# Selection table loaded and staged inside the projection phase; attention probabilities in three step buffers, with the value matmuls issued two steps at a time

A Trainium2 kernel in raw Bass, reviewed for correctness before it was run.

## The reference

~~~python
import numpy as np
import jax
import jax.numpy as jnp
def _softmax(x, axis=-1):
    return jax.nn.softmax(x, axis=axis)
def _gelu(x):
    return jax.nn.gelu(x, approximate=True)
def _silu(x):
    return jax.nn.silu(x)
def _sigmoid(x):
    return jax.nn.sigmoid(x)
def _layernorm(x, axis=-1, eps=1e-05):
    m = jnp.mean(x, axis=axis, keepdims=True)
    v = jnp.var(x, axis=axis, keepdims=True)
    return (x - m) / jnp.sqrt(v + eps)
def _scatter_add(tgt, idx, src, axis=0):
    return tgt.at[idx].add(src)
def _segment_sum(src, seg, n):
    return jax.ops.segment_sum(src, seg, n)
kernel_name = 'mk_macaron_d1_jaxref_r8_64c3c9'
def setup_inputs(seed: int=0):
    np.random.seed(seed)
    _w = jnp.asarray
    def _L0_attn_setup():
        import jax, jax.numpy as jnp
        import numpy as np
        import math
        DIM = 128
        HEADS = 16
        DIM_K = DIM // HEADS
        SEQ = 256
        def _rope_tables(seq_len, dim):
            pos = jnp.arange(seq_len, dtype=jnp.float32)[:, None]
            freqs = jnp.exp(jnp.arange(0, dim, 2, dtype=jnp.float32) * (-math.log(10000.0) / dim))
            ang = pos * freqs
            return (jnp.cos(ang), jnp.sin(ang))
        def _apply_rope(x, cos, sin):
            even = x[..., ::2]
            odd = x[..., 1::2]
            return jnp.concatenate([even * cos - odd * sin, even * sin + odd * cos], axis=-1)
        key = jax.random.key(seed)
        ks = jax.random.split(key, 6)
        B, S, D = (2, SEQ, DIM)
        scale = 1.0 / math.sqrt(D)
        return {'x': jax.random.normal(ks[0], (B, S, D), dtype=jnp.float32), 'wq': jax.random.normal(ks[1], (D, D), dtype=jnp.float32) * scale, 'wk': jax.random.normal(ks[2], (D, D), dtype=jnp.float32) * scale, 'wv': jax.random.normal(ks[3], (D, D), dtype=jnp.float32) * scale, 'wo_w': jax.random.normal(ks[4], (D, D), dtype=jnp.float32) * scale, 'wo_b': jax.random.normal(ks[5], (D,), dtype=jnp.float32) * 0.01}
    _L0_attn_in = _L0_attn_setup()
    def _L0_ffn_setup():
        import jax, jax.numpy as jnp
        import numpy as np
        E = 16
        K = 4
        B, S, H, I = (4, 128, 128, 256)
        key = jax.random.key(seed)
        k0, k1, k2, k3 = jax.random.split(key, 4)
        scale = 0.02
        return {'hidden_states': jax.random.normal(k0, (B, S, H), jnp.float32), 'router_w': jax.random.normal(k1, (H, E), jnp.float32) * scale, 'router_b': jnp.zeros((E,), jnp.float32), 'w1': jax.random.normal(k2, (E, H, I), jnp.float32) * scale, 'b1': jnp.zeros((E, I), jnp.float32), 'w2': jax.random.normal(k3, (E, I, H), jnp.float32) * scale, 'b2': jnp.zeros((E, H), jnp.float32)}
    _L0_ffn_in = _L0_ffn_setup()
    _d = {'L0_attn_x': _L0_attn_in['x'], 'L0_attn_wq': _L0_attn_in['wq'], 'L0_attn_wk': _L0_attn_in['wk'], 'L0_attn_wv': _L0_attn_in['wv'], 'L0_attn_wo_w': _L0_attn_in['wo_w'], 'L0_attn_wo_b': _L0_attn_in['wo_b'], 'L0_ffn_router_w': _L0_ffn_in['router_w'], 'L0_ffn_router_b': _L0_ffn_in['router_b'], 'L0_ffn_w1': _L0_ffn_in['w1'], 'L0_ffn_b1': _L0_ffn_in['b1'], 'L0_ffn_w2': _L0_ffn_in['w2'], 'L0_ffn_b2': _L0_ffn_in['b2']}
    _x0 = _d['L0_attn_x']
    _d['L0_attn_x'] = jax.random.normal(jax.random.fold_in(jax.random.key(seed), 1), (1, 2048, 128), dtype=_x0.dtype)
    del _x0
    return _d
def reference(L0_attn_x, L0_attn_wq, L0_attn_wk, L0_attn_wv, L0_attn_wo_w, L0_attn_wo_b, L0_ffn_router_w, L0_ffn_router_b, L0_ffn_w1, L0_ffn_b1, L0_ffn_w2, L0_ffn_b2):
    def _L0_attn_ref(x, wq, wk, wv, wo_w, wo_b):
        import jax, jax.numpy as jnp
        import numpy as np
        import math
        DIM = 128
        HEADS = 16
        DIM_K = DIM // HEADS
        SEQ = 256
        def _rope_tables(seq_len, dim):
            pos = jnp.arange(seq_len, dtype=jnp.float32)[:, None]
            freqs = jnp.exp(jnp.arange(0, dim, 2, dtype=jnp.float32) * (-math.log(10000.0) / dim))
            ang = pos * freqs
            return (jnp.cos(ang), jnp.sin(ang))
        def _apply_rope(x, cos, sin):
            even = x[..., ::2]
            odd = x[..., 1::2]
            return jnp.concatenate([even * cos - odd * sin, even * sin + odd * cos], axis=-1)
        B, S, D = x.shape
        cos, sin = _rope_tables(S, D)
        Q = _apply_rope(jnp.einsum('bsd,ed->bse', x, wq), cos, sin)
        K = _apply_rope(jnp.einsum('bsd,ed->bse', x, wk), cos, sin)
        V = jnp.einsum('bsd,ed->bse', x, wv)
        Q = Q.reshape(B, S, HEADS, DIM_K).transpose(0, 2, 1, 3)
        K = K.reshape(B, S, HEADS, DIM_K).transpose(0, 2, 1, 3)
        V = V.reshape(B, S, HEADS, DIM_K).transpose(0, 2, 1, 3)
        scores = jnp.einsum('bhqd,bhkd->bhqk', Q, K) / math.sqrt(DIM_K)
        weights = jax.nn.softmax(scores, axis=-1)
        out = jnp.einsum('bhqk,bhkd->bhqd', weights, V)
        out = out.transpose(0, 2, 1, 3).reshape(B, S, D)
        return jnp.einsum('bsd,ed->bse', out, wo_w) + wo_b
    def _L0_ffn_ref(hidden_states, router_w, router_b, w1, b1, w2, b2):
        import jax, jax.numpy as jnp
        import numpy as np
        E = 16
        K = 4
        B, S, H, I = (4, 128, 128, 256)
        b, s, h = hidden_states.shape
        logits = hidden_states @ router_w + router_b
        probs = jax.nn.softmax(logits, axis=-1)
        topw, topi = jax.lax.top_k(probs, K)
        topw = topw / jnp.sum(topw, axis=-1, keepdims=True)
        combine = jnp.sum(jax.nn.one_hot(topi, E, dtype=hidden_states.dtype) * topw[..., None], axis=2)
        x = hidden_states.reshape(b * s, h)
        c = combine.reshape(b * s, E)
        def body(acc, expert):
            w1e, b1e, w2e, b2e, ce = expert
            hmid = jax.nn.gelu(x @ w1e + b1e, approximate=False)
            return (acc + (hmid @ w2e + b2e) * ce[:, None], None)
        out, _ = jax.lax.scan(body, jnp.zeros_like(x), (w1, b1, w2, b2, c.T))
        return out.reshape(b, s, h)
    x = L0_attn_x
    x = x + 0.5 * _L0_ffn_ref(_layernorm(x, axis=-1), L0_ffn_router_w, L0_ffn_router_b, L0_ffn_w1, L0_ffn_b1, L0_ffn_w2, L0_ffn_b2)
    x = x + _L0_attn_ref(_layernorm(x, axis=-1), L0_attn_wq, L0_attn_wk, L0_attn_wv, L0_attn_wo_w, L0_attn_wo_b)
    x = x + 0.5 * _L0_ffn_ref(_layernorm(x, axis=-1), L0_ffn_router_w, L0_ffn_router_b, L0_ffn_w1, L0_ffn_b1, L0_ffn_w2, L0_ffn_b2)
    return x
_drawn_inputs = setup_inputs
def setup_inputs(seed=0):
    import zlib
    import numpy as np
    out = dict(_drawn_inputs(seed))
    spreads = {'L0_ffn_router_b': (0.0, 0.1), 'L0_ffn_b1': (0.0, 0.8), 'L0_ffn_b2': (0.0, 0.1)}
    factors = {'L0_attn_wo_b': 4.698, 'L0_ffn_w1': 2.998, 'L0_ffn_w2': 2.694}
    for name, (base, spread) in spreads.items():
        noise = np.random.default_rng([zlib.crc32(name.encode()), seed]).standard_normal(out[name].shape)
        drawn = base * np.exp(spread * noise) if base else spread * noise
        out[name] = jnp.asarray(drawn.astype(out[name].dtype))
    for name, factor in factors.items():
        out[name] = (out[name] * factor).astype(out[name].dtype)
    return out
~~~

## The kernel before

This version passed the check below.

Parts that the change does not touch are left out, as marked.

~~~python
from contextlib import ExitStack
import concourse.bass as bass
from concourse import mybir
F32 = mybir.dt.float32
F32R = mybir.dt.float32r
ALU = mybir.AluOpType
ACT = mybir.ActivationFunctionType
AX_X = mybir.AxisListType.X
P = 128
SEQ = 2048
DIM = 128
NT = SEQ // P
BLK = 512
NB = SEQ // BLK
TPB = BLK // P
E = 16
TOPK = 4
INNER = 256
HALVES = INNER // P
UNITS = E * HALVES
TURN = 10
HEADS = 16
DK = DIM // HEADS
HG = 4
NG = HEADS // HG
QUAD = 32
ROW_M = 3 * DK
VW = DK + 1
EPS = 1e-5
SCALE = DK ** -0.5
# ... lines 31 to 51 left out
def block_tiles(tok, b):
    return tok[:, b * TPB:(b + 1) * TPB, :] if isinstance(b, int) else tok[:, bass.ds(b * TPB, TPB), :]
def block_stats(nc, chain, x_tok, st, mv, b):
    for t in range(b * TPB, (b + 1) * TPB):
        last = nc.vector.bn_stats(st[:, t, :], x_tok[:, t, :])
# ... lines 57 to 59 left out
    chain.link(last)
def inverse_deviation(nc, dve, chain, mv, var, small, sem_var, sem_sqrt):
    nc.vector.tensor_scalar(var[:], mv[:, :, 1], EPS, None, ALU.add).then_inc(sem_var, 1)
    dve.wait_ge(sem_sqrt, 1)
    chain.link(nc.vector.reciprocal(small[:, 1, :], small[:, 0, :]))
# ... lines 65 to 67 left out
    chain.link(nc.vector.tensor_tensor(small[:, 4, :], small[:, 2, :], small[:, 1, :], ALU.mult))
def normalize_block(nc, x_tok, mv, small, h_tok, b, sem_h):
    for t in range(b * TPB, (b + 1) * TPB):
        last = nc.vector.tensor_scalar(h_tok[:, t, :], x_tok[:, t, :], mv[:, t, 0:1], small[:, 4, t:t + 1],
# ... lines 72 to 77 left out
def ffn_phase(nc, nm, dram, consts, x_tok, st, mv, weights, first, ahead=None):
    w1h, w1l, w2h, w2l, b2h, b2l, rw2 = weights
    ident, identr, onehot, b1, rb = (consts[n] for n in ("ident", "identr", "onehot", "b1", "rb"))
    with ExitStack() as ctx:
        def sb(name, shape, dt=F32):
            return ctx.enter_context(nc.sbuf_tensor(nm + name, shape, dt))
        def pb(name, shape):
            return ctx.enter_context(nc.psum_tensor(nm + name + "_ps", shape, F32))
        def sem(name):
            return ctx.enter_context(nc.semaphore(nm + name))
# ... lines 88 to 110 left out
        CH = 1024
        NCH = E * INNER // CH
        if first:
            w1f, w2f = sb("w1f", [P, E * INNER]), sb("w2f", [P, E * INNER])
            b2f, rwf = sb("b2f", [P, DIM]), sb("rwf", [P, E])
            s_x = [sem(f"x{b}") for b in range(NB)]
            s_small = sem("small_in")
            s_w = [[sem(f"w{m + 1}_{c}") for c in range(NCH)] for m in range(2)]
            s_hi, s_small_lo = sem("weights_hi"), sem("small_lo")
            s_wlo, s_rw, s_ahead = sem("weights_lo"), sem("router_zeros"), sem("loaded_ahead")
            wqk, wv, sel = ahead
            onehot_in = yl[0:2 * E, :]
            sel_in = w1f[:, 0:4 * NG * P].rearrange("p (f c) -> p f c", f=4)
            s_tables, s_onehot, s_hi_last = sem("tables"), sem("onehot_loaded"), sem("weights_hi_last_chunk")
        s_out = sem("out")
        s_dve, s_act = sem("dve_chain"), sem("act_chain")
        s_var, s_sqrt, s_h = sem("var"), sem("sqrt"), sem("h_tok")
        s_tp, s_hh, s_hl = sem("h_transposed"), sem("hh"), sem("hl")
        s_lg, s_lm, s_ex, s_c2 = sem("logits"), sem("logits_less_max"), sem("exp"), sem("c2")
        s_ctp, s_c2T = sem("c2_transposed"), sem("c2T")
        s_mid, s_gelu, s_cb, s_gc = sem("mid"), sem("gelu"), sem("cb"), sem("gc")
        s_ghi, s_glo, s_down, s_acc = sem("gh"), sem("gl"), sem("down"), sem("acc_copied")
# ... lines 133 to 135 left out
        SLOTS = 4
        block = ctx.enter_context(nc.Block())
        @block.sync
        def _(sp):
            if first:
                xv = dram["x"].rearrange("(t p) d -> p t d", p=P)
                for b in range(NB):
                    sp.dma_start(x_tok[:, b * TPB:(b + 1) * TPB, :], xv[:, b * TPB:(b + 1) * TPB, :]).then_inc(s_x[b], 16)
                epc = CH // INNER
                for c in range(NCH):
                    sp.dma_start(w1f[:, c * CH:(c + 1) * CH].rearrange("p (e i) -> p e i", i=INNER),
                                 dram["w1"][c * epc:(c + 1) * epc].rearrange("e p i -> p e i")).then_inc(s_w[0][c], 16)
                    sp.dma_start(w2f[:, c * CH:(c + 1) * CH].rearrange("p (e t h) -> p e t h", t=HALVES, h=DIM),
                                 dram["w2"][c * epc:(c + 1) * epc].rearrange("e (t p) h -> p e t h", p=P)).then_inc(s_w[1][c], 16)
                for dst, src in ((wqk[:], "wqk"), (wv[:], "wv"), (sel_in, "sel")):
                    sp.wait_ge(s_wlo, 2 * NCH)
                    sp.dma_start(dst, dram[src]).then_inc(s_ahead, 16)
                sp.wait_ge(s_ahead, 16 * 3)
            else:
                ov = dram["out"].rearrange("(t p) d -> p t d", p=P)
                for b in range(NB):
                    sp.wait_ge(s_xn, b + 1)
                    sp.dma_start(ov[:, b * TPB:(b + 1) * TPB, :], x_tok[:, b * TPB:(b + 1) * TPB, :]).then_inc(s_out, 16)
                sp.wait_ge(s_out, 16 * NB)
        @block.gpsimd
        def _(pool):
            if first:
                nc.gpsimd.memset(f32(onehot[:]), 0.0).then_inc(s_onehot, 1)
                pool.wait_ge(s_small, 16 * 5)
                pool.wait_ge(s_onehot, 16 + 1)
                nc.gpsimd.tensor_copy(onehot[0:2 * E, :], onehot_in).then_inc(s_tables, 1)
                nc.gpsimd.tensor_copy(identr[:], ident[:]).then_inc(s_tables, 1)
            nc.gpsimd.memset(f32(c2[:]), 0.0).then_inc(s_init, 1)
            nc.gpsimd.memset(first_e[:], 1.0).then_inc(s_init, 1)
            if first:
                for c in range(NCH):
                    for m, (dst, src, hi) in enumerate(((w1l, w1f, w1h), (w2l, w2f, w2h))):
                        s = slice(c * CH, (c + 1) * CH)
                        if c == NCH - 1:
                            pool.wait_ge(s_w[m][c], 16)
                            nc.gpsimd.tensor_copy(hi[:, s], src[:, s]).then_inc(s_hi_last, 1)
                            pool.wait_ge(s_hi_last, m + 1)
                        else:
                            pool.wait_ge(s_hi, 2 + 2 * c + m + 1)
                        nc.gpsimd.tensor_tensor(dst[:, s], src[:, s], f32(hi[:, s]), ALU.subtract).then_inc(s_wlo, 1)
                pool.wait_ge(s_ahead, 16 * 3)
                nc.gpsimd.tensor_copy(sel[:], sel_in).then_inc(s_tables, 1)
        @block.scalar
        def _(act):
            if first:
                for dst, src in ((ident[:], "ident"), (b1[:], "b1"), (rb[:], "rb"), (b2f[:], "b2"), (rwf[:], "rw")):
                    act.dma_start(dst, dram[src]).then_inc(s_small, 16)
                act.dma_start(onehot_in, dram["onehot"]).then_inc(s_onehot, 16)
                act.wait_ge(s_small, 16 * 5)
                act.wait_ge(s_rw, 1)
                for dst, src in ((rw2[:, 0:E], rwf[:]), (b2h[:], b2f[:])):
                    nc.scalar.copy(dst, src).then_inc(s_hi, 1)
            act.wait_ge(s_var, 1)
            nc.scalar.activation(small[:, 0, :], var[:], ACT.Sqrt).then_inc(s_sqrt, 1)
            if first:
                def split_high(c):
                    for m, (dst, src) in enumerate(((w1h, w1f), (w2h, w2f))):
                        act.wait_ge(s_w[m][c], 16)
                        nc.scalar.copy(dst[:, c * CH:(c + 1) * CH], src[:, c * CH:(c + 1) * CH]).then_inc(s_hi, 1)
                split_high(0)
            def copy_logits(b):
                if first and b == 0:
                    act.wait_ge(s_tables, 1)
                act.wait_ge(s_lt, b + 1)
                nc.scalar.activation(lT[:, b * BLK:(b + 1) * BLK], cb[0:2 * E, b % 2, :],
# ... lines 206 to 211 left out
            copy_logits(NB - 1)
            if first:
                split_high(1)
            act.wait_ge(s_lm, 1)
            nc.scalar.activation(ex[:], lg[:], ACT.Exp).then_inc(s_ex, 1)
            if first:
                split_high(2)
# ... lines 219 to 250 left out
        def _(dve):
# ... lines 252 to 300 left out
            def gate(b, u):
                U = b * UNITS + u
# ... lines 303 to 307 left out
            def step(b, u):
                if not (isinstance(b, int) and (b, u) == (NB - 1, UNITS - 1)):
                    gate(b, u + 1)
                U = b * UNITS + u
# ... lines 312 to 320 left out
            FINISH = (5, 6, 7, 9)
# ... lines 322 to 324 left out
            def finish(b, part):
# ... lines 326 to 328 left out
                elif first:
                    if part == 3:
                        nc.vector.tensor_copy(block_tiles(mv, b), mv_b[:]).then_inc(s_mv, 1)
                        return
                    for t in range(TPB):
# ... lines 334 to 344 left out
        def _(pe):
# ... lines 346 to 350 left out
            def logits(b):
# ... lines 352 to 355 left out
                nc.tensor.matmul(cb[:, b % 2, :], rw2[:], hh[:, s], start=True, stop=False)
                nc.tensor.matmul(cb[:, b % 2, :], rw2[:], hl[:, s], start=False, stop=True).then_inc(s_lt, 1)
            def logits_to_tokens(b):
                pe.wait_ge(s_ltc, b + 1)
# ... lines 360 to 375 left out
            def mids(b, u):
                e, half = u % UNITS // HALVES, u % HALVES
                U = b * UNITS + u
# ... lines 379 to 381 left out
                if first and u < UNITS and w.start % CH == 0:
                    pe.wait_ge(s_wlo, 2 * (w.start // CH) + 1)
                ts = bass.ts(b + u // UNITS, BLK)
                for n, (wp, hp) in enumerate(((w1h, hh), (w1h, hl), (w1l, hh))):
                    mm = nc.tensor.matmul(mid[:, u % 4, :], wp[:, w], hp[:, ts], start=(n == 0), stop=(n == 2))
                mm.then_inc(s_mid, 1)
            def spread(b, e):
                G = b * E + e
                if not (isinstance(G, int) and G < 2):
                    pe.wait_ge(s_gc, 2 * G - 2)
                nc.tensor.matmul(cb[:, e % 2, :], onehot[:, e % E * P:(e % E + 1) * P], c2T[:, bass.ts(b + e // E, BLK)],
                                 start=True, stop=True).then_inc(s_cb, 1)
            for u in range(3):
                mids(0, u)
            pe.wait_ge(s_c2, 1)
            if first:
                pe.wait_ge(s_tables, 2)
            for b in range(NB):
                for t in range(TPB):
# ... lines 401 to 409 left out
            LEAD = 3
            def step(b, u):
# ... lines 412 to 417 left out
                if u == 0:
                    if isinstance(b, int) and b == 0:
                        pe.wait_ge(s_c2T, NB - 1)
                    pe.wait_ge(s_acc, b + 1)
# ... lines 422 to 424 left out
                w = slice((e * HALVES + half) * DIM, (e * HALVES + half + 1) * DIM)
                if first and w.start % CH == 0:
                    pe.wait_ge(s_wlo, 2 * (w.start // CH) + 2)
                for n, (wp, gp) in enumerate(((w2h, gh), (w2h, gl), (w2l, gh))):
                    mm = nc.tensor.matmul(acc[:], wp[:, w], gp[:, u % 4, :], start=False,
                                          stop=(u == UNITS - 1 and n == 2))
                mm.then_inc(s_down, 1)
                if u == 3:
                    if isinstance(b, int) and b == 0:
                        pe.wait_ge(s_c2T, NB)
                    else:
                        transpose_y(b - 1)
            def transpose_y(b):
                pe.wait_ge(s_acc, b + 2)
                for t in range(TPB):
                    mm = nc.tensor.transpose(aux[:, t * P:(t + 1) * P], yT[:, t * P:(t + 1) * P], ident[:])
                mm.then_inc(s_yt, 1)
            blocks_loop(pe, step)
            transpose_y(NB - 1)
def load_queries(sp, qm, s_qm, q_scratch, b, g):
    for h in range(HG):
        rows = slice(QUAD * h, QUAD * (h + 1))
        src = q_scratch[b, g, rows] if isinstance(b, int) else q_scratch[bass.ds(b, 1), g, rows].squeeze(0)
        sp.dma_start(f32(qm[g][rows, h, :]), src).then_inc(s_qm[g], 16)
def project_phase(nc, dram, consts, x_tok, mv, kr, hT, wqk, sel, qm, s_qm, q_scratch):
    nm = "pr_"
    ident = consts["ident"]
    with ExitStack() as ctx:
        def sb(name, shape, dt=F32):
            return ctx.enter_context(nc.sbuf_tensor(nm + name, shape, dt))
        def sem(name):
            return ctx.enter_context(nc.semaphore(nm + name))
        work = sb("work", [P, 4, BLK])
        h_tok = work[:].rearrange("p a (t d) -> p (a t) d", d=DIM)
        ra, rbm = work[:, 0:2, :], work[:, 2:4, :]
        var, small = sb("var", [P, NT]), sb("small", [P, 5, NT])
        RB = 3
        rope = sb("rope", [P, RB, 2, BLK])
        ones = sb("ones_rows", [P, 1])
        rr = sb("rot", [P, 2, BLK])
        rh, rl = sb("rot_hi", [P, 2, BLK], F32R), sb("rot_lo", [P, 2, BLK], F32R)
        qs = sb("qs", [P, 4, BLK], F32R)
        pj = ctx.enter_context(nc.psum_tensor(nm + "pj", [P, 4, BLK], F32))
        rp = ctx.enter_context(nc.psum_tensor(nm + "rp", [P, 4, BLK], F32))
        s_ones, s_zero, s_dve = sem("ones_loaded"), sem("zeros"), sem("dve_chain")
        s_rope = [sem(f"rope{b}") for b in range(NB)]
        s_var, s_sqrt, s_h, s_tp, s_hT = sem("var"), sem("sqrt"), sem("h"), sem("tp"), sem("hT")
        s_pj, s_pjr, s_rot, s_rh, s_rl = sem("pj"), sem("pj_read"), sem("rot"), sem("rh"), sem("rl")
        s_rp, s_ev = sem("replicated"), sem("replicated_read")
        s_qst = [sem(f"q_stored{g}") for g in range(NG)]
        block = ctx.enter_context(nc.Block())
        @block.sync
        def _(sp):
            sp.dma_start(ones[:], dram["ones_rows"]).then_inc(s_ones, 16)
            def load_rope(b):
                if b >= RB:
                    sp.wait_ge(s_pjr, 2 * (b - RB + 1))
                sp.dma_start(rope[:, b % RB], dram["rope"][:, :, b * BLK:(b + 1) * BLK]).then_inc(s_rope[b], 16)
            for b in range(RB):
                load_rope(b)
            for b in range(NB):
                for gi in range(NG):
                    sp.wait_ge(s_ev, (2 * b) * NG + gi + 1)
                    sp.dma_start(q_scratch[b, gi], f32(qs[:, gi, :])).then_inc(s_qst[gi], 16)
                if b + RB < NB:
                    load_rope(b + RB)
                if b == 0:
                    for g in range(3):
                        sp.wait_ge(s_qst[g], 16)
                        sp.wait_ge(s_zero, g + 1)
                        load_queries(sp, qm, s_qm, q_scratch, 0, g)
            for gi in range(NG):
                sp.wait_ge(s_qst[gi], 16 * NB)
        @block.gpsimd
        def _(pool):
            for g in range(NG):
                nc.gpsimd.memset(f32(qm[g][:]), 0.0).then_inc(s_zero, 1)
        @block.scalar
        def _(act):
            act.wait_ge(s_var, 1)
            nc.scalar.activation(small[:, 0, :], var[:], ACT.Sqrt).then_inc(s_sqrt, 1)
            act.wait_ge(s_ones, 16)
            for b in range(NB):
                act.wait_ge(s_tp, b + 1)
                nc.scalar.copy(hT[:, b * BLK:(b + 1) * BLK], rp[:, b, :]).then_inc(s_hT, 1)
            def high(J):
                act.wait_ge(s_rot, J + 1)
# ... lines 512 to 515 left out
            for b in range(NB):
                for j in range(2):
                    J = 2 * b + j
                    if J + 1 < 2 * NB:
                        high(J + 1)
                    for gi in range(NG):
                        act.wait_ge(s_rp, J * NG + gi + 1)
                        if j == 0:
                            if b:
                                act.wait_ge(s_qst[gi], 16 * b)
                            nc.scalar.copy(qs[:, gi, :], rp[:, gi, :]).then_inc(s_ev, 1)
                        else:
                            nc.scalar.activation(kr[:, gi, b * BLK:(b + 1) * BLK], rp[:, gi, :], ACT.Identity,
                                                 bias=ones[:, 0:1]).then_inc(s_ev, 1)
        @block.vector
# ... lines 531 to 555 left out
        def _(pe):
            def project(J):
# ... lines 558 to 561 left out
                for m in range(2):
                    w = slice((2 * j + m) * DIM, (2 * j + m + 1) * DIM)
                    mm = nc.tensor.matmul(pj[:, 2 * j + m, :], wqk[:, w], hT[:, b * BLK:(b + 1) * BLK], start=True, stop=True)
                mm.then_inc(s_pj, 1)
            for b in range(NB):
                pe.wait_ge(s_h, b + 1)
                transpose_block(nc, rp[:, b, :], h_tok, b, ident, s_tp)
                if b == 1:
                    project(0)
            project(1)
            pe.wait_ge(s_hT, NB)
            for J in range(2 * NB):
                j = J % 2
                if J + 2 < 2 * NB:
                    project(J + 2)
                pe.wait_ge(s_rl, J + 1)
                for gi in range(NG):
                    if J:
                        pe.wait_ge(s_ev, (J - 1) * NG + gi + 1)
                    w = slice(gi * P, (gi + 1) * P)
                    nc.tensor.matmul(rp[:, gi, :], sel[:, 2 * j, w], rh[:, j, :], start=True, stop=False)
                    mm = nc.tensor.matmul(rp[:, gi, :], sel[:, 2 * j + 1, w], rl[:, j, :], start=False, stop=True)
                    mm.then_inc(s_rp, 1)
def attention_phase(nc, dram, consts, x_tok, st, mv, kr, hT, wv, qm, s_qm, q_scratch):
    nm = "at_"
    ident, identr = consts["ident"], consts["identr"]
    STEPS = SEQ // P
    CHUNKS = SEQ // BLK
    MU = HG * TPB * CHUNKS
    PER = MU // STEPS
    LEAD = 3 * PER
    NGR = NB * NG
    RING = 3
    PROLOGUE = [("max", 0, u) for u in range(MU)] + [("max", 1, u) for u in range(PER)] + [("rows", 0, 0)]
    PROLOGUE += [("max", 1, u) for u in range(PER, LEAD)]
    WINDOW = [[("max", 1 + u // MU, u % MU) for u in range(LEAD + s * PER, LEAD + (s + 1) * PER)] for s in range(STEPS)]
    WINDOW[3].insert(0, ("acc", -1, 0))
    WINDOW[14].insert(0, ("rows", 1, 0))
    FLAT = [item for items in WINDOW for item in items]
    assert len(FLAT) % RING == 0
    O_BANK, X_BANK = (FLAT.index(("acc", -1, 0)) + 1) % RING, (FLAT.index(("acc", -1, 0)) + 2) % RING
    def place(item):
        return FLAT.index(item)
    with ExitStack() as ctx:
        def sb(name, shape, dt=F32):
            return ctx.enter_context(nc.sbuf_tensor(nm + name, shape, dt))
        def sem(name):
            return ctx.enter_context(nc.semaphore(nm + name))
        def pb(name, shape):
            return ctx.enter_context(nc.psum_tensor(nm + name + "_ps", shape, F32))
        v = sb("v", [P, NT, HEADS, VW])
        probs = sb("probs", [P, 4, 2 * BLK])
        mpart = sb("mpart", [P, 2, HG * TPB, CHUNKS])
        mx = sb("mx", [P, HG * TPB])
        mfull = sb("mfull", [P, TPB, P], F32R)
        mrows = sb("mrows", [P, BLK], F32R)
        acc_s = sb("acc_s", [P, BLK])
        rden = sb("rden", [P, TPB, HG])
        o_all = hT[:].rearrange("p (t d) -> p t d", d=DIM)
        oT = sb("oT", [P, BLK])
        wo, wob = sb("wo", [P, DIM]), sb("wob", [P, DIM])
        warm = sb("warm", [P, 1])
        st_ps = pb("st", [P, 2, 2 * BLK])
        ring = pb("ring", [P, RING, BLK])
        acc = pb("acc", [P, BLK])
        s_vp, s_ve, s_dve, s_fin = sem("v_done"), sem("v_copied"), sem("dve_chain"), sem("last_blocks")
        s_in, s_init = sem("in"), sem("init")
        s_mrow = sem("max_rows_stored")
        s_st, s_exp, s_pv = sem("scores"), sem("exp"), sem("pv")
        s_mx, s_red, s_mm = sem("max_scores"), sem("max_reduced"), sem("max_chain")
        s_mt, s_mr = sem("max_transposed"), sem("max_rows")
        s_accs, s_at, s_rd, s_o = sem("acc_copied"), sem("acc_transposed"), sem("rden"), sem("o")
        s_ot, s_oc, s_pr = sem("oT"), sem("oT_copied"), sem("projected")
        block = ctx.enter_context(nc.Block())
        def wait(eng, s, value):
            if not (isinstance(value, int) and value <= 0):
                eng.wait_ge(s, value)
        def groups(eng, group):
# ... lines 640 to 647 left out
        @block.sync
        def _(sp):
            for dst, src in ((wo[:], "wo"), (wob[:], "wob")):
                sp.dma_start(dst, dram[src]).then_inc(s_in, 16)
            def store_max_rows(k):
                for h in range(HG):
                    rows = slice(QUAD * h + ROW_M, QUAD * h + ROW_M + 2)
                    sp.dma_start(f32(qm[k % NG][rows, h, :]), f32(mrows[rows, :])).then_inc(s_mrow, 16)
            sp.wait_ge(s_mr, 1)
            store_max_rows(0)
            def group(G, k, it):
                if exists(G + 3):
                    wait(sp, s_st, G * 2 * STEPS)
                    load_queries(sp, qm, s_qm, q_scratch, it + (k + 3) // NG, (k + 3) % NG)
                if exists(G + 1):
                    sp.wait_ge(s_mr, G + 2)
                    store_max_rows(k + 1)
            groups(sp, group)
        @block.gpsimd
        def _(pool):
            nc.gpsimd.memset(f32(mfull[:]), 0.0).then_inc(s_init, 1)
            nc.gpsimd.memset(v[:, :, :, DK:VW], 1.0).then_inc(s_init, 1)
        @block.scalar
        def _(act):
            def copy_max_rows(G, bank):
                wait(act, s_mt, G + 1)
                wait(act, s_mrow, G * 64)
                nc.scalar.copy(mrows[:], ring[:, bank, :]).then_inc(s_mr, 1)
            def copy_acc(G):
                wait(act, s_pv, G * STEPS + STEPS)
                nc.scalar.copy(acc_s[:], acc[:]).then_inc(s_accs, 1)
            for b in range(NB):
                act.wait_ge(s_vp, b + 1)
                nc.scalar.copy(v[:, b * TPB:(b + 1) * TPB, :, 0:DK].rearrange("p t h d -> p (t h) d"),
                               st_ps[:, b // 2, b % 2 * BLK:(b % 2 + 1) * BLK].rearrange("p (n d) -> p n d", d=DK)).then_inc(s_ve, 1)
            copy_max_rows(0, (PROLOGUE.index(("rows", 0, 0)) - len(PROLOGUE)) % RING)
            def group(G, k, it):
                for s in range(STEPS):
                    T = G * STEPS + s
                    if s == 1 and k:
                        copy_acc(G - 1)
                    for pair in range(2):
                        if s == 14 and pair == 0 and exists(G + 1):
                            copy_max_rows(G + 1, place(("rows", 1, 0)) % RING)
                        act.wait_ge(s_st, T * 2 + pair + 1)
                        wait(act, s_pv, T - 1)
                        nc.scalar.activation(probs[:, 2 * (s % 2) + pair, :], st_ps[:, pair, :], ACT.Exp,
                                             scale=SCALE).then_inc(s_exp, 1)
            groups(act, group)
            nc.scalar.activation(warm[:], ident[:, 0:1], ACT.Sqrt)
            copy_acc(NGR - 1)
        @block.vector
        def _(dve):
            nc.vector.memset(acc[:], 0.0).then_inc(s_init, 1)
            def reduce_max(G, k, u, bank):
                V = G * MU + u
                if u == 0:
                    wait(dve, s_mm, G * 3 - 3)
                dve.wait_ge(s_mx, V + 1)
                nc.vector.tensor_reduce(mpart[:, k % 2, u // CHUNKS, u % CHUNKS:u % CHUNKS + 1], ring[:, bank, :], AX_X, ALU.max).then_inc(s_red, 1)
            def negate_max(G, k):
                dve.wait_ge(s_red, G * MU + MU)
                nc.vector.tensor_reduce(mx[:], mpart[:, k % 2], AX_X, ALU.max).then_inc(s_mm, 1)
                dve.wait_ge(s_mm, G * 3 + 1)
                wait(dve, s_mt, G)
                mf = mfull[:].rearrange("p t (h r) -> p t h r", r=QUAD)
                mq = mx[:].rearrange("p (h t) -> p t h", t=TPB)
                if isinstance(G, int) and G == 0:
                    dve.wait_ge(s_init, 3)
                nc.vector.tensor_scalar(mf[:, :, :, ROW_M], mq, -1.0, None, ALU.mult).then_inc(s_mm, 1)
# ... lines 718 to 763 left out
        def _(pe):
            def bank_free(G, n):
# ... lines 766 to 776 left out
                if kind == "max":
                    pe.wait_ge(s_red, (G + ahead) * MU + u + 1)
                elif kind == "rows":
                    pe.wait_ge(s_mr, G + ahead + 1)
                else:
                    wait(pe, s_o, G + ahead + 1)
            def max_scores(G, k, it, u, bank):
                V, g = G * MU + u, k % NG
                h, t, c = u // (TPB * CHUNKS), u // CHUNKS % TPB, u % CHUNKS
                if u == 0:
                    pe.wait_ge(s_qm[g], 64 * (it + k // NG + 1))
                nc.tensor.matmul(ring[:, bank, :], qm[g][:, h, t * P:(t + 1) * P],
                                 kr[:, g, c * BLK:(c + 1) * BLK], start=True, stop=True).then_inc(s_mx, 1)
            def transpose_max(G, bank):
                pe.wait_ge(s_mm, G * 3 + 3)
                for t in range(TPB):
                    mm = nc.tensor.matmul(ring[:, bank, t * P:(t + 1) * P], mfull[:, t, :], identr[:], start=True, stop=True)
                mm.then_inc(s_mt, 1)
            def transpose_acc(G, bank):
# ... lines 796 to 799 left out
            def scores(G, k, s, head):
                T, g, pair = G * STEPS + s, k % NG, head // 2
                if head % 2 == 0:
                    wait(pe, s_exp, T * 2 + pair - 1)
                mm = nc.tensor.matmul(st_ps[:, pair, head % 2 * BLK:(head % 2 + 1) * BLK], kr[:, g, s * P:(s + 1) * P],
                                      qm[g][:, head, :], start=True, stop=True)
                if head % 2:
                    mm.then_inc(s_st, 1)
            def values(G, k, s):
                g = k % NG
                pe.wait_ge(s_exp, G * 2 * STEPS + 2 * s + 2)
                if s == 0:
                    wait(pe, s_accs, G)
                for h in range(HG):
                    mm = nc.tensor.matmul(acc[QUAD * h:QUAD * h + VW, :], v[:, s, g * HG + h, :],
                                          probs[:, 2 * (s % 2) + h // 2, (h % 2) * BLK:(h % 2 + 1) * BLK],
                                          start=(s == 0), stop=(s == STEPS - 1), skip_group_check=True)
                mm.then_inc(s_pv, 1)
            def project_values(t):
                at = t % (NT // 2) * P
                mm = nc.tensor.matmul(st_ps[:, t // (NT // 2), at:at + P], hT[:, t * P:(t + 1) * P], wv[:],
                                      start=True, stop=True)
                if t % TPB == TPB - 1:
                    mm.then_inc(s_vp, 1)
            for n, (kind, G, u) in enumerate(PROLOGUE, -len(PROLOGUE)):
                bank_free(0, n)
                if kind == "max" and G == 0 and u % (MU // NT) == 0:
                    project_values(u // (MU // NT))
                if kind == "rows":
                    transpose_max(0, n % RING)
                else:
                    max_scores(G, G, 0, u, n % RING)
            pe.wait_ge(s_init, 3)
            pe.wait_ge(s_ve, NB)
            def group(G, k, it):
                for s in range(STEPS):
# ... lines 836 to 838 left out
                    for item in WINDOW[s]:
                        kind, ahead, u = item
                        n = place(item)
                        if not exists(G + ahead) or (kind == "acc" and k == 0):
                            continue
                        if kind == "max":
                            units.append((ahead, u, n))
                            continue
                        bank_free(G, n)
                        if kind == "acc":
                            transpose_acc(G - 1, n % RING)
                        else:
                            transpose_max(G + 1, n % RING)
                    for head in range(HG):
                        scores(G, k, s, head)
                        for ahead, u, n in units[head:head + 1]:
                            bank_free(G, n)
                            max_scores(G + ahead, k + ahead, it, u, n % RING)
                    if s:
                        values(G, k, s - 1)
                    elif k:
                        values(G - 1, k - 1, STEPS - 1)
                    if isinstance(G, int) and G == NGR - 1 and 4 <= s < 13:
                        if (s - 4) % 3 == 0:
                            transpose_o((s - 4) // 3)
                        if (s - 4) % 3 == 1:
                            project_out((s - 4) // 3)
            def transpose_o(b):
                pe.wait_ge(s_o, (b + 1) * NG)
                if b == 0:
                    pe.wait_ge(s_in, 32)
                transpose_block(nc, ring[:, O_BANK, :], o_all, b, ident, s_ot)
            def project_out(b):
                pe.wait_ge(s_oc, b + 1)
                for t in range(TPB):
                    mm = nc.tensor.matmul(ring[:, X_BANK, t * P:(t + 1) * P], oT[:, t * P:(t + 1) * P], wo[:],
                                          start=True, stop=True)
                mm.then_inc(s_pr, 1)
            groups(pe, group)
            values(NGR - 1, NG - 1, STEPS - 1)
            bank_free(NGR, place(("acc", -1, 0)))
            transpose_acc(NGR - 1, place(("acc", -1, 0)) % RING)
            transpose_o(NB - 1)
            project_out(NB - 1)
def macaron_kernel(nc, dram):
    with ExitStack() as ctx:
        def sb(name, shape, dt=F32):
            return ctx.enter_context(nc.sbuf_tensor(name, shape, dt))
        x_tok = sb("x_tok", [P, NT, DIM])
        w1h, w1l = sb("w1h", [P, E * INNER], F32R), sb("w1l", [P, E * INNER], F32R)
        w2h, w2l = sb("w2h", [P, E * INNER], F32R), sb("w2l", [P, E * INNER], F32R)
        b2h, b2l = sb("b2h", [P, DIM], F32R), sb("b2l", [P, DIM], F32R)
        rw2 = sb("rw2", [P, P], F32R)
        consts = {
            "ident": sb("ident", [P, P]), "identr": sb("identr", [P, P], F32R),
            "onehot": sb("onehot", [P, E * P], F32R), "b1": sb("b1", [P, E * HALVES]), "rb": sb("rb", [2 * E, 1]),
        }
        weights = (w1h, w1l, w2h, w2l, b2h, b2l, rw2)
        st, mv = sb("st", [P, NT, 6]), sb("mv", [P, NT, 2])
        wqk, wv = sb("wqk", [P, 4 * DIM]), sb("wv", [P, DIM])
        sel = sb("sel", [P, 4, NG * P], F32R)
        q_scratch = nc.dram_tensor("q_scratch", [NB, NG, P, BLK], F32, kind="Internal").ap()
        ffn_phase(nc, "f1_", dram, consts, x_tok, st, mv, weights, first=True, ahead=(wqk, wv, sel))
        with ExitStack() as kv:
            kr = kv.enter_context(nc.sbuf_tensor("kr", [P, NG, SEQ], F32R))
            hT = kv.enter_context(nc.sbuf_tensor("hT", [P, SEQ], F32))
            qm = [kv.enter_context(nc.sbuf_tensor(f"qm{g}", [P, HG, BLK], F32R)) for g in range(NG)]
            s_qm = [kv.enter_context(nc.semaphore(f"queries_loaded{g}")) for g in range(NG)]
            project_phase(nc, dram, consts, x_tok, mv, kr, hT, wqk, sel, qm, s_qm, q_scratch)
            attention_phase(nc, dram, consts, x_tok, st, mv, kr, hT, wv, qm, s_qm, q_scratch)
        ffn_phase(nc, "f2_", dram, consts, x_tok, st, mv, weights, first=False)
def shape_constants(np):
    even, odd = np.arange(0, DIM, 2), np.arange(1, DIM, 2)
    pos = np.arange(SEQ, dtype=np.float32)
    freqs = np.exp(np.arange(0, DIM, 2, dtype=np.float32) * np.float32(-np.log(10000.0) / DIM)).astype(np.float32)
    ang = (freqs[:, None] * pos[None, :]).astype(np.float32)
    cos, sin = np.cos(ang), np.sin(ang)
    rope = np.stack([np.concatenate([cos, cos]), np.concatenate([-sin, sin])], axis=1).astype(np.float32)
    onehot = np.zeros((2 * E, E, P), np.float32)
    for e in range(E):
        onehot[e, e] = onehot[E + e, e] = 1.0
    sel = np.zeros((P, 4, NG, HG, QUAD), np.float32)
    rows = (((0, 2)), (1,), (0, 1), (2,))
    for f, thirds in enumerate(rows):
        for third in thirds:
            for g in range(NG):
                for h in range(HG):
                    for d in range(DK):
                        sel[(g * HG + h) * DK + d, f, g, h, third * DK + d] = 1.0
    ones_rows = np.zeros((HG, QUAD), np.float32)
    ones_rows[:, ROW_M:ROW_M + 2] = 1.0
    return {"rope": rope, "onehot": onehot.reshape(2 * E, E * P), "sel": sel.reshape(P, 4, NG * P),
            "ones_rows": ones_rows.reshape(P, 1), "ident": np.eye(P, dtype=np.float32),
            "perm_a": np.concatenate([even, odd]), "perm_b": np.concatenate([odd, even])}
def kernel(L0_attn_x, L0_attn_wq, L0_attn_wk, L0_attn_wv, L0_attn_wo_w, L0_attn_wo_b, L0_ffn_router_w,
# ... lines 934 to 953 left out
    dram = {n: nc.dram_tensor("in_" + n, a.shape, F32, kind="ExternalInput").ap() for n, a in arrays.items()}
    dram["out"] = nc.dram_tensor("out", (SEQ, DIM), F32, kind="ExternalOutput").ap()
# ... lines 956 to 959 left out
~~~

## The change

The selection table `sel` is needed only by the projection phase, so it becomes a tensor of that phase. It is loaded through the still idle `qs` buffer and rounded to float32r by GpSimd. The 8 KiB this frees pays for a third step buffer of attention probabilities. With three buffers, TensorE issues the value matmuls of two key steps back to back at every even step, which gives longer runs of matmuls of one kind.

~~~diff
--- before.py
+++ after.py
@@ -117,11 +117,10 @@
             s_small = sem("small_in")
             s_w = [[sem(f"w{m + 1}_{c}") for c in range(NCH)] for m in range(2)]
             s_hi, s_small_lo = sem("weights_hi"), sem("small_lo")
             s_wlo, s_rw, s_ahead = sem("weights_lo"), sem("router_zeros"), sem("loaded_ahead")
-            wqk, wv, sel = ahead
+            wqk, wv = ahead
             onehot_in = yl[0:2 * E, :]
-            sel_in = w1f[:, 0:4 * NG * P].rearrange("p (f c) -> p f c", f=4)
             s_tables, s_onehot, s_hi_last = sem("tables"), sem("onehot_loaded"), sem("weights_hi_last_chunk")
         s_out = sem("out")
         s_dve, s_act = sem("dve_chain"), sem("act_chain")
         s_var, s_sqrt, s_h = sem("var"), sem("sqrt"), sem("h_tok")
@@ -146,12 +145,11 @@
                     sp.dma_start(w1f[:, c * CH:(c + 1) * CH].rearrange("p (e i) -> p e i", i=INNER),
                                  dram["w1"][c * epc:(c + 1) * epc].rearrange("e p i -> p e i")).then_inc(s_w[0][c], 16)
                     sp.dma_start(w2f[:, c * CH:(c + 1) * CH].rearrange("p (e t h) -> p e t h", t=HALVES, h=DIM),
                                  dram["w2"][c * epc:(c + 1) * epc].rearrange("e (t p) h -> p e t h", p=P)).then_inc(s_w[1][c], 16)
-                for dst, src in ((wqk[:], "wqk"), (wv[:], "wv"), (sel_in, "sel")):
-                    sp.wait_ge(s_wlo, 2 * NCH)
+                for dst, src in ((wqk[:], "wqk"), (wv[:], "wv")):
                     sp.dma_start(dst, dram[src]).then_inc(s_ahead, 16)
-                sp.wait_ge(s_ahead, 16 * 3)
+                sp.wait_ge(s_ahead, 16 * 2)
             else:
                 ov = dram["out"].rearrange("(t p) d -> p t d", p=P)
                 for b in range(NB):
                     sp.wait_ge(s_xn, b + 1)
@@ -177,10 +175,8 @@
                             pool.wait_ge(s_hi_last, m + 1)
                         else:
                             pool.wait_ge(s_hi, 2 + 2 * c + m + 1)
                         nc.gpsimd.tensor_tensor(dst[:, s], src[:, s], f32(hi[:, s]), ALU.subtract).then_inc(s_wlo, 1)
-                pool.wait_ge(s_ahead, 16 * 3)
-                nc.gpsimd.tensor_copy(sel[:], sel_in).then_inc(s_tables, 1)
         @block.scalar
         def _(act):
             if first:
                 for dst, src in ((ident[:], "ident"), (b1[:], "b1"), (rb[:], "rb"), (b2f[:], "b2"), (rwf[:], "rw")):
@@ -445,9 +441,9 @@
     for h in range(HG):
         rows = slice(QUAD * h, QUAD * (h + 1))
         src = q_scratch[b, g, rows] if isinstance(b, int) else q_scratch[bass.ds(b, 1), g, rows].squeeze(0)
         sp.dma_start(f32(qm[g][rows, h, :]), src).then_inc(s_qm[g], 16)
-def project_phase(nc, dram, consts, x_tok, mv, kr, hT, wqk, sel, qm, s_qm, q_scratch):
+def project_phase(nc, dram, consts, x_tok, mv, kr, hT, wqk, qm, s_qm, q_scratch):
     nm = "pr_"
     ident = consts["ident"]
     with ExitStack() as ctx:
         def sb(name, shape, dt=F32):
@@ -463,19 +459,23 @@
         ones = sb("ones_rows", [P, 1])
         rr = sb("rot", [P, 2, BLK])
         rh, rl = sb("rot_hi", [P, 2, BLK], F32R), sb("rot_lo", [P, 2, BLK], F32R)
         qs = sb("qs", [P, 4, BLK], F32R)
+        sel = sb("sel", [P, 4, NG * P], F32R)
         pj = ctx.enter_context(nc.psum_tensor(nm + "pj", [P, 4, BLK], F32))
         rp = ctx.enter_context(nc.psum_tensor(nm + "rp", [P, 4, BLK], F32))
         s_ones, s_zero, s_dve = sem("ones_loaded"), sem("zeros"), sem("dve_chain")
         s_rope = [sem(f"rope{b}") for b in range(NB)]
+        s_sel_in, s_sel = [sem(f"sel_loaded{f}") for f in range(4)], sem("sel")
         s_var, s_sqrt, s_h, s_tp, s_hT = sem("var"), sem("sqrt"), sem("h"), sem("tp"), sem("hT")
         s_pj, s_pjr, s_rot, s_rh, s_rl = sem("pj"), sem("pj_read"), sem("rot"), sem("rh"), sem("rl")
         s_rp, s_ev = sem("replicated"), sem("replicated_read")
         s_qst = [sem(f"q_stored{g}") for g in range(NG)]
         block = ctx.enter_context(nc.Block())
         @block.sync
         def _(sp):
+            for f in range(4):
+                sp.dma_start(f32(qs[:, f, :]), dram["sel"][:, f, :]).then_inc(s_sel_in[f], 16)
             sp.dma_start(ones[:], dram["ones_rows"]).then_inc(s_ones, 16)
             def load_rope(b):
                 if b >= RB:
                     sp.wait_ge(s_pjr, 2 * (b - RB + 1))
@@ -496,8 +496,11 @@
             for gi in range(NG):
                 sp.wait_ge(s_qst[gi], 16 * NB)
         @block.gpsimd
         def _(pool):
+            for f in range(4):
+                pool.wait_ge(s_sel_in[f], 16)
+                nc.gpsimd.tensor_copy(sel[:, f, :], f32(qs[:, f, :])).then_inc(s_sel, 1)
             for g in range(NG):
                 nc.gpsimd.memset(f32(qm[g][:]), 0.0).then_inc(s_zero, 1)
         @block.scalar
         def _(act):
@@ -569,8 +572,9 @@
                 if b == 1:
                     project(0)
             project(1)
             pe.wait_ge(s_hT, NB)
+            pe.wait_ge(s_sel, 4)
             for J in range(2 * NB):
                 j = J % 2
                 if J + 2 < 2 * NB:
                     project(J + 2)
@@ -609,9 +613,10 @@
             return ctx.enter_context(nc.semaphore(nm + name))
         def pb(name, shape):
             return ctx.enter_context(nc.psum_tensor(nm + name + "_ps", shape, F32))
         v = sb("v", [P, NT, HEADS, VW])
-        probs = sb("probs", [P, 4, 2 * BLK])
+        probs = sb("probs", [P, 3, 2, 2 * BLK])
+        BUFFER = (1, 0, 2, 0)
         mpart = sb("mpart", [P, 2, HG * TPB, CHUNKS])
         mx = sb("mx", [P, HG * TPB])
         mfull = sb("mfull", [P, TPB, P], F32R)
         mrows = sb("mrows", [P, BLK], F32R)
@@ -689,10 +694,10 @@
                     for pair in range(2):
                         if s == 14 and pair == 0 and exists(G + 1):
                             copy_max_rows(G + 1, place(("rows", 1, 0)) % RING)
                         act.wait_ge(s_st, T * 2 + pair + 1)
-                        wait(act, s_pv, T - 1)
-                        nc.scalar.activation(probs[:, 2 * (s % 2) + pair, :], st_ps[:, pair, :], ACT.Exp,
+                        wait(act, s_pv, T - 1 if s % 2 else T - 3)
+                        nc.scalar.activation(probs[:, BUFFER[s % 4], pair, :], st_ps[:, pair, :], ACT.Exp,
                                              scale=SCALE).then_inc(s_exp, 1)
             groups(act, group)
             nc.scalar.activation(warm[:], ident[:, 0:1], ACT.Sqrt)
             copy_acc(NGR - 1)
@@ -811,9 +816,9 @@
                 if s == 0:
                     wait(pe, s_accs, G)
                 for h in range(HG):
                     mm = nc.tensor.matmul(acc[QUAD * h:QUAD * h + VW, :], v[:, s, g * HG + h, :],
-                                          probs[:, 2 * (s % 2) + h // 2, (h % 2) * BLK:(h % 2 + 1) * BLK],
+                                          probs[:, BUFFER[s % 4], h // 2, (h % 2) * BLK:(h % 2 + 1) * BLK],
                                           start=(s == 0), stop=(s == STEPS - 1), skip_group_check=True)
                 mm.then_inc(s_pv, 1)
             def project_values(t):
                 at = t % (NT // 2) * P
@@ -853,11 +858,13 @@
                         scores(G, k, s, head)
                         for ahead, u, n in units[head:head + 1]:
                             bank_free(G, n)
                             max_scores(G + ahead, k + ahead, it, u, n % RING)
-                    if s:
+                    if s and s % 2 == 0:
+                        values(G, k, s - 2)
                         values(G, k, s - 1)
-                    elif k:
+                    elif s == 0 and k:
+                        values(G - 1, k - 1, STEPS - 2)
                         values(G - 1, k - 1, STEPS - 1)
                     if isinstance(G, int) and G == NGR - 1 and 4 <= s < 13:
                         if (s - 4) % 3 == 0:
                             transpose_o((s - 4) // 3)
@@ -874,8 +881,9 @@
                     mm = nc.tensor.matmul(ring[:, X_BANK, t * P:(t + 1) * P], oT[:, t * P:(t + 1) * P], wo[:],
                                           start=True, stop=True)
                 mm.then_inc(s_pr, 1)
             groups(pe, group)
+            values(NGR - 1, NG - 1, STEPS - 2)
             values(NGR - 1, NG - 1, STEPS - 1)
             bank_free(NGR, place(("acc", -1, 0)))
             transpose_acc(NGR - 1, place(("acc", -1, 0)) % RING)
             transpose_o(NB - 1)
@@ -895,17 +903,16 @@
         }
         weights = (w1h, w1l, w2h, w2l, b2h, b2l, rw2)
         st, mv = sb("st", [P, NT, 6]), sb("mv", [P, NT, 2])
         wqk, wv = sb("wqk", [P, 4 * DIM]), sb("wv", [P, DIM])
-        sel = sb("sel", [P, 4, NG * P], F32R)
         q_scratch = nc.dram_tensor("q_scratch", [NB, NG, P, BLK], F32, kind="Internal").ap()
-        ffn_phase(nc, "f1_", dram, consts, x_tok, st, mv, weights, first=True, ahead=(wqk, wv, sel))
+        ffn_phase(nc, "f1_", dram, consts, x_tok, st, mv, weights, first=True, ahead=(wqk, wv))
         with ExitStack() as kv:
             kr = kv.enter_context(nc.sbuf_tensor("kr", [P, NG, SEQ], F32R))
             hT = kv.enter_context(nc.sbuf_tensor("hT", [P, SEQ], F32))
             qm = [kv.enter_context(nc.sbuf_tensor(f"qm{g}", [P, HG, BLK], F32R)) for g in range(NG)]
             s_qm = [kv.enter_context(nc.semaphore(f"queries_loaded{g}")) for g in range(NG)]
-            project_phase(nc, dram, consts, x_tok, mv, kr, hT, wqk, sel, qm, s_qm, q_scratch)
+            project_phase(nc, dram, consts, x_tok, mv, kr, hT, wqk, qm, s_qm, q_scratch)
             attention_phase(nc, dram, consts, x_tok, st, mv, kr, hT, wv, qm, s_qm, q_scratch)
         ffn_phase(nc, "f2_", dram, consts, x_tok, st, mv, weights, first=False)
 def shape_constants(np):
     even, odd = np.arange(0, DIM, 2), np.arange(1, DIM, 2)
~~~

## The check

The check is the build for the chip, then a run in the instruction-level simulator with its race detector on. The run must end, and the outputs must be finite and agree with the reference within bounds. The ways it can end:

A. it passes
B. a data race: two accesses to the same memory (SBUF, PSUM or DRAM) that nothing orders, a PSUM bank conflict among them
C. a semaphore race: a wait that different increments can meet, or an increment or clear that is not ordered with a wait and can change what the wait sees
D. deadlock or hang: instructions wait on each other for ever, whether the build finds the cycle, the simulator stops, or the run times out
E. NaN or inf turns up in an output or on the way
F. wrong values: finite, but they differ from the reference by more than the check allows
G. a read of memory that was never written or still holds another tile's data, or an access out of bounds
H. the build refuses the kernel: no space, an operand or instruction that the hardware rules do not allow, or a check of the builder such as low-precision accumulation
I. the chip stops the program with an error

## The review, before the run

**Probability buffers, the riskiest part.** `BUFFER = (1, 0, 2, 0)` puts odd steps in buffer 0 and even steps alternately in 1 and 2. STEPS is 16, so `s % 4` equals `T % 4` across groups.
- An odd T reuses the buffer of T-2. Its reader `values(T-2)` raises `s_pv` to T-1, and ACT waits for T-1.
- An even T reuses the buffer of T-4. Its reader raises `s_pv` to T-3, and ACT waits for T-3.
- Across a group boundary, s=2 (T=16G+2) overwrites the buffer of step 14 of the previous group. It waits for 16G-1, which is the count after that step's values.
- Reads follow `pe.wait_ge(s_exp, G * 2 * STEPS + 2 * s + 2)`, which means both pairs of the step are written.

**Coverage and order of the value matmuls.** Even steps 2 to 14 issue values 0 to 13. Step 0 of the next group issues 14 and 15, and the tail after `groups` issues the last two. Each step is issued once and in ascending order, so `s_pv`, `start=(s == 0)` and the sums keep their meaning.

**Deadlock.** `scores` at T waits for the exp of T-1.
- For even T, that exp needs `s_pv >= T-2`. PE issued `values(T-3)` at the end of step T-2, so the count is there.
- For odd T, that exp needs only T-4, and the count is already T-1.
- At the boundary, `copy_acc(G - 1)` at ACT step 1 needs 16G, which PE reaches at the end of step 0. The exp of step 1 also needs 16G.
- `values(G, k, 0)` now runs at PE step 2 and needs `s_accs >= G`, which ACT gives at its step 1. `transpose_acc` at step 3 comes later still.
- At step 14, `transpose_max` precedes the scores. ACT's `copy_max_rows` therefore does not depend on values that are still pending.

**Accumulator.** ACT reads `acc` after all 16 values of the group. PE restarts the bank after `s_accs`. `acc_s` is overwritten only after `values(G, 15)`, which PE issues after the previous group's transpose.

**Staging through `qs`.** SP loads four slices, each with its own semaphore. Pool waits 16 on each, copies, and gives `s_sel` 1, four in all. PE waits `pe.wait_ge(s_sel, 4)` before the J loop, which holds the first use of `sel`; `project(J)` does not read it. ACT's first write of `qs` waits for `s_rp`, which is raised only by matmuls after that PE wait. Pool's reads and the load are therefore ordered before it through the chain. The stores from `qs` follow `s_ev`.

**Query zeroing.** Pool's memsets of `qm` now come after the copies. `load_queries` still waits for `s_zero`, and SP issues the `sel` loads first, so there is no cycle.

**First FFN phase.** `wqk` and `wv` have memory of their own, so dropping the `s_wlo` wait exposes nothing. The old wait protected `sel_in`, which lay over `w1f`. Two loads give 32 and the wait is `16 * 2`. The visible `s_tables` waits are 1 and 2, and both increments remain.

**Space.** Usable SBUF is about 208 KiB per partition (the Trainium skill, "SBUF — State Buffer"), or 212,992 bytes. The projection phase totals about 211,000 bytes, unchanged, since `sel` only moves. Attention loses 8 KiB of `sel` and gains 8 KiB of `probs`, for about 205,100 bytes. Five more semaphores are few.

**Shapes, dtypes and numerics.** `dram["sel"][:, f, :]` and `qs[:, f, :]` are both 128 by 512. `sel` is still written as float32r by a GpSimd copy, and its entries are 0 and 1. Every exp fills a whole pair of 1024 columns before it is read.

**Least trust.** The ACT line `wait(act, s_pv, T - 1 if s % 2 else T - 3)` at group boundaries deserves the least trust. A small remainder lies in omitted lines that could index `probs` in its old shape.

Chances: A 91%, B 3%, C 1%, D 2%, E 0.5%, F 1%, G 0.5%, H 1%, I 0%.

Forecast: A

## The result

The version passed the check.

## Which parts matter

Each of these was run through the same check:

- the change without its part at lines 121 to 153 (from `wqk, wv, sel = ahead`) of the kernel before: was refused by the build ("ValueError: not enough values to unpack (expected 3, got 2) /   line 965, in kernel: macaron_kernel(nc, dram) /   line 910, in macaron_kernel: ffn_phase(nc, "f1_", dram, consts, x_tok, st, mv, weights, first=True, ahead=(wqk, wv))")

## Why

The version passed, so no fault was found in the build or in the simulated run. The reasons below are read from the code. The one run with a part left out tests only a small piece of them.

**Third probability buffer.** `BUFFER = (1, 0, 2, 0)` has period 4, and 4 divides STEPS = 16, so `s % 4` picks the same buffer as the global step T.
- An odd T rewrites the buffer of T-2. `wait(act, s_pv, T - 1 if s % 2 else T - 3)` asks for T-1, the count once values(T-2) are done.
- An even T rewrites the buffer of T-4 and asks for T-3, the count once values(T-4) are done.

A second order covers the same pairs. ACT also waits `act.wait_ge(s_st, T * 2 + pair + 1)`. In TensorE's program order, values(T-2) for odd T and values(T-4) for even T come before the scores of T. The Trainium skill, "PSUM — Partial Sum Buffer", says matmuls complete in program order. Whether the race detector would accept this order alone is not run.

A slip that neither order covers is the old two-buffer layout, indexed by `2 * (s % 2)`, kept with the wait T-3. For even T, the exp would then overwrite the buffer of T-2, while values(T-2) are issued only at the end of step T, after the scores. That is a race (not run).

**Paired value matmuls.** Even steps 2 to 14 issue values 0 to 13, and step 0 of the next group issues 14 and 15. The last two follow `groups(pe, group)`. NGR is 16, so `s_pv` ends at 256, and the last `copy_acc` waits for 15 × 16 + 16 = 256. Without the added `values(NGR - 1, NG - 1, STEPS - 2)` it would stop at 255, and ACT would wait for ever (not run).

**Staging `sel` through `qs`.** Each slice is loaded under its own semaphore, and Pool waits for 16 on it before it copies. TensorE waits `pe.wait_ge(s_sel, 4)` before the J loop. ACT's first write of `qs` waits on `s_rp`, which only matmuls after that point raise. The one wait thus guards both TensorE's read of `sel` and the reuse of `qs`. Without it both would be unordered by the lines shown (not run).

**First FFN phase.** Two loads give 32, and SP waits `16 * 2`. A wait left at `16 * 3` would never be met (not run). The dropped `s_wlo` wait had protected `w1f` under `sel_in`, and no load but that of `w1` goes there now.

**Space.** Summing the declarations gives 210,952 bytes per partition in projection and 205,064 in attention. The skill's page "SBUF — State Buffer" gives about 208 KiB usable, or 212,992 bytes. With `sel` still in the outer scope, attention would need 213,256 and by this count would not fit (not run).

**The run with a part left out.** Without the part from `wqk, wv, sel = ahead`, the build stopped with "not enough values to unpack (expected 3, got 2)". This shows only that the callee must match the caller's shorter tuple. It stopped before any semaphore was exercised, so it says nothing on the `s_ahead` count or the dropped wait. No run singles out the buffer choice, the relaxed wait, the tail call or `s_sel`. No timing is shown either, so the benefit of pairing is unsettled.

## On a chip

The pass does not show how this runs on a chip: no chip run and no timing are shown. ACT's exp reads one half of `st_ps` while TensorE may write the other. By the declaration these halves lie in different PSUM banks, which is what the Trainium skill's PSUM page asks for, but this kernel's overlap was not tried on hardware.

## The review in hindsight

The forecast of A was right. The deciding step was matching each buffer's reuse distance to the count waited for: T-2 for odd steps against T-1, T-4 for even steps against T-3, then checking that it held across the group boundary. Counting where each pair of values is issued in TensorE's order then ruled out a hang.

Two things could have been sharper. The review named `wait(act, s_pv, T - 1 if s % 2 else T - 3)` as the place of least trust and credited the order to `s_pv` alone. It did not note that the `s_st` wait, with TensorE's program order, already puts the old buffer's reader before the new exp. The assignment of buffers carries more of the weight than that line.

It also counted the space of the new layout but not of the alternative. By the same count, attention with three buffers and `sel` in the outer scope would exceed the limit, which explains why `sel` moves in the same change.

The omitted lines were rightly left as a small remainder.

## What to carry to other kernels

When work is issued later in batches, recount for each buffer how many steps lie between a write and the last read of what it replaces, and check that the buffer pattern's period divides the loop length. Count the increments up to the tail after the loop against the final wait. When a loaded table leaves a tuple, change the unpacking, the number of loads and the wait's count together: here the build caught the unpacking, while no run shown tries a wrong count. When a load is staged through a buffer that is used later, find the chain from the last staged read to the first new write.
